# A change to a kernel

A Trainium2 kernel in Tile. Each change is traced through the code before it is run; then its result is given, and at the end why.

## The inputs

From the reference program:

~~~python
kernel_name = 'mk_gps_d1_gnn_r8_cf39e1'
~~~

The reference program's inputs, by name, type and shape:

~~~text
x: float32 [12500, 256]
src: int32 [200000]
dst: int32 [200000]
edge_weight: float32 [200000]
L0_gnn_W: float32 [256, 256]
L0_gnn_b: float32 [256]
L0_mix_Wqkv: float32 [1536, 256]
L0_mix_Wout: float32 [256, 512]
L0_mix_bout: float32 [256]
L0_ffn_gate_w: float32 [256, 8]
L0_ffn_gate_b: float32 [8]
L0_ffn_w1: float32 [8, 256, 1024]
L0_ffn_b1: float32 [8, 1024]
L0_ffn_w2: float32 [8, 1024, 256]
L0_ffn_b2: float32 [8, 256]
~~~

## The kernel

This version passes the check below. Parts that the changes do not touch are left out, as marked.

~~~python
from contextlib import ExitStack
import concourse.bass as bass
import concourse.tile as tile
from concourse import mybir
from concourse.bass import ds
from concourse._compat import with_exitstack
F32 = mybir.dt.float32
F32R = mybir.dt.float32r
BF = mybir.dt.bfloat16
I32 = mybir.dt.int32
AF = mybir.ActivationFunctionType
OP = mybir.AluOpType
# ... lines 13 to 16 left out
N, D, NE = 12500, 256, 200000
H, DH = 8, 64
E, F, CAP = 8, 1024, 1954
# ... lines 20 to 39 left out
RW = D + 4
# ... lines 41 to 44 left out
W = 4
# ... lines 46 to 48 left out
BIG = 1.0e6
FMAX = 3.4028234663852886e38
MAGIC = 12582912.0
@with_exitstack
def gps_layer(ctx: ExitStack, tc: tile.TileContext, x, src, dst, ew, gW, gb, Wqkv, Wout, bout,
              gate_w, gate_b, w1, b1, w2, b2, out):
    nc = tc.nc
    V, S, G, T, SY = nc.vector, nc.scalar, nc.gpsimd, nc.tensor, nc.sync
# ... lines 57 to 61 left out
    b1_d = dram.tile([E, 128, F // 128], F32, name="b1_d")
# ... lines 63 to 68 left out
    dif = cst.tile([128, 128], I32, name="dif")
    G.iota(dif, pattern=[[1, 128]], base=0, channel_multiplier=-1)
    ident = cst.tile([128, 128], F32, name="ident")
    V.tensor_scalar(ident, dif, 0.0, None, op0=OP.is_equal)
# ... lines 73 to 75 left out
    V.tensor_scalar(lows, dif, 0.0, None, op0=OP.is_gt)
    V.scalar_tensor_tensor(lows, identb, HOT, lows, op0=OP.mult, op1=OP.add)
    lowi = cst.tile([128, 128], BF, name="lowi")
    V.tensor_scalar(lowi, dif, 0.0, None, op0=OP.is_ge)
# ... lines 80 to 85 left out
    ut_i = cst.tile([128, CT, CT + 1], I32, name="ut_i")
    G.iota(ut_i, pattern=[[-1, CT], [1, CT + 1]], base=0, channel_multiplier=0)
    U = cst.tile([128, CT, CT + 1], BF, name="U")
    V.tensor_scalar(U, ut_i, 0.0, None, op0=OP.is_gt)
# ... lines 90 to 100 left out
    V.scalar_tensor_tensor(bhl, brow[:, 0], first, brow[:, 1], op0=OP.mult, op1=OP.add)
# ... lines 102 to 107 left out
    def split(hi, lo, v):
        S.activation(hi, v, AF.Copy)
        V.tensor_tensor(lo, v, hi, op=OP.subtract)
    def half(lo, h, l, v):
        if lo:
            V.tensor_tensor(l, v, h, op=OP.subtract)
        else:
            S.activation(h, v, AF.Copy)
    HL = ((0, 0), (0, 1), (1, 0))
    def mul3(p, lhs, rhs, first=True, last=True):
        for i, (h, k) in enumerate(HL):
            for c in range(2):
                T.matmul(p, lhs(h, c), rhs(k, c), start=(first and i == 0 and c == 0), stop=(last and i == 2 and c == 1))
    Mw = cst.tile([128, 2, 2, D], F32R, name="Mw")
    ga = ctx.enter_context(tc.tile_pool(name="ga", bufs=2))
    zr = ga.tile([128, 512], F32, name="zr", bufs=1)
    G.memset(zr, 0.0)
    def zero_fill(v):
        v = v.rearrange("a b -> (a b)").rearrange("(p q) -> p q", p=128)
        per = v.shape[1]
        for q in range(0, per, 512):
            n = min(per, q + 512) - q
            SY.dma_start(v[:, q:q + n], zr[:, :n])
            yield
# ... lines 132 to 138 left out
    with tc.tile_pool(name="ep0", bufs=1) as ep0:
        si = ep0.tile([EB, EC], I32, name="si")
        di = ep0.tile([EB, EC], I32, name="di")
# ... lines 142 to 146 left out
        V.tensor_scalar(sb, sf, 1.0 / B, -(B - 1) / (2 * B), op0=OP.mult, op1=OP.add)
        V.tensor_scalar(sb, sb, MAGIC, None, op0=OP.add)
        V.tensor_scalar(sb, sb, MAGIC, None, op0=OP.subtract)
        V.tensor_copy(sbh, sb)
        V.scalar_tensor_tensor(sf, sb, -float(B), sf, op0=OP.mult, op1=OP.add)
        V.tensor_copy(key, di)
        V.scalar_tensor_tensor(key, key, 128.0, sf, op0=OP.mult, op1=OP.add)
# ... lines 154 to 167 left out
    b1r = wp.tile([E * F // 128, 128], F32, name="b1r")
# ... lines 169 to 175 left out
    def sort_one(c):
# ... lines 177 to 179 left out
        V.tensor_tensor(d["O"], io4[:EB, None, :NS].to_broadcast([EB, 4, NS, 4]), wide(sbh[:, cs], NS),
                        op=OP.is_equal)
    def sort_hot(c):
        d = C[c]
        d["pf"] = sps.tile([NS, CT + 1], F32, name="pq")
        for t in range(CT):
            T.matmul(d["pf"], d["O"][:, t // 4, :, t % 4], U[:EB, t, :], start=(t == 0), stop=(t == CT - 1))
        d["oi"] = so.tile([NS, 1], I32, name="oi", bufs=6)
        of = so.tile([NS, 1], F32, name="of")
        V.tensor_scalar(of, cnt[:, 0:1], float(LCAP), 2.0, op0=OP.min, op1=OP.mult)
# ... lines 190 to 199 left out
    def sort_count(c, g):
        d = C[c]
        pc = d["pc", g] = sps.tile([EB, 4, NS], F32, name="pc")
        T.matmul(pc, lows[:EB, :EB], d["O"][:, g].rearrange("p s t -> p t s"), start=True, stop=False)
        for t in range(4):
            T.matmul(pc[:, t, :], d["cc"][:, 4 * g + t:4 * g + t + 1].to_broadcast([NS, EB]),
# ... lines 206 to 225 left out
    def sort_hit(c):
        d = C[c]
        d["R"] = so.tile([EB, 4, RC, 4], BF, name="R")
        V.tensor_tensor(d["R"], io4[:EB, None, :RC].to_broadcast([EB, 4, RC, 4]), wide(d["rk"], RC), op=OP.is_equal)
        d["Rm"] = so.tile([EB, 4, 4, RC, 2], F32, name="Rm")
    def sort_value(c, k):
        d = C[c]
        cs = slice(c * CT, (c + 1) * CT)
        V.tensor_tensor(d["Rm"][:, :, :, :, k], d["R"].rearrange("p g r t -> p g t r"),
                        (key, wv)[k][:, cs].rearrange("p (g t) -> p g t", t=4)[:, :, :, None].to_broadcast([EB, 4, 4, RC]),
                        op=OP.mult)
# ... lines 237 to 242 left out
    def sort_place(c, u):
# ... lines 244 to 246 left out
        for t in range(4 * u, 4 * u + 4):
            T.matmul(d["pm"], d["Of"][:, u, t % 4, :], d["Rm"][:, u, t % 4], start=(t == 0), stop=(t == CT - 1))
# ... lines 249 to 266 left out
    def sort_gen():
        for i in range(NCH + 3):
            for s, st in enumerate(STEPS):
# ... lines 270 to 272 left out
                yield (i - 2 if s >= 2 else i - 3), COST[s]
    sg = sort_gen()
    with tc.tile_pool(name="zp", bufs=2) as zp:
# ... lines 276 to 296 left out
        def ln_norm(g):
# ... lines 298 to 300 left out
            V.scalar_tensor_tensor(r[:, 1, :nb], mv.pop(g)[:, :nb, 0], -1.0, r[:, 0, :nb], op0=OP.mult, op1=OP.mult)
# ... lines 302 to 306 left out
        def ln_gen():
            ln_load(0)
            ln_load(4)
            for g in range(0, NT + 4, 4):
                if g < NT:
                    ln_stats(g)
                yield
# ... lines 314 to 317 left out
                yield
# ... lines 319 to 326 left out
        for k, _ in sg:
# ... lines 328 to 330 left out
            while lns < 58 * sdone0 / (8 * CH[1]):
# ... lines 332 to 335 left out
    at = wcst.enter_context(tc.tile_pool(name="at", bufs=2, side="right"))
# ... lines 337 to 365 left out
    def parts(k, q):
# ... lines 367 to 369 left out
        ki = ga.tile([128, GB, tb], I32, name="ki", padded_shape=[128, GB, max(TB[2] - TB[1], TB[3] - TB[2])])
        V.tensor_copy(ki[:, :ng], mt[:, :ng, :, 0])
        ds_ = ml[k, "dst", q] = ga.tile([128, GB, tb], I32, name="dsti", padded_shape=[128, GB, max(TB[2] - TB[1], TB[3] - TB[2])])
# ... lines 373 to 376 left out
    def fetch(k, i):
        b, t = divmod(i, TB[k + 1] - TB[k])
        q, j = divmod(b, GB)
# ... lines 380 to 383 left out
    def select(k, i):
        b, t = divmod(i, TB[k + 1] - TB[k])
        q, j = divmod(b, GB)
        sel[i] = ga.tile([128, B], F32, name="s1", bufs=7)
        V.tensor_scalar(sel[i], iof[:, :B], ml[k, "sl", q][:, j, t:t + 1], ml[k, "mt", q][:, j, t, 1:2],
                        op0=OP.is_equal, op1=OP.mult)
# ... lines 390 to 409 left out
    def gather(k, beside):
# ... lines 411 to 419 left out
        for i in range(nt):
            q, r = divmod(i, GB * tb)
# ... lines 422 to 430 left out
            p, t = divmod(i, 2 * tb)
# ... lines 432 to 435 left out
            T.matmul(acc[p][:, t // tb], sel.pop(i), gt.pop(i), start=(t % tb == 0), stop=(t % tb == tb - 1))
# ... lines 437 to 442 left out
    def attn_gen():
# ... lines 444 to 448 left out
        for a in range(8):
            p = aps.tile([128, 2, 128], F32, name="kvp")
            for c in range(2):
                T.matmul(p[:, c, :], wkv[:, a, c * 128:(c + 1) * 128], cent, start=True, stop=True)
            split(WkvT[:, 0, :, a * 128:(a + 1) * 128], WkvT[:, 1, :, a * 128:(a + 1) * 128], p)
            yield (440, 400, 400)
        for a in range(2):
            p = aps.tile([128, 2, 128], F32, name="kvp")
            for c in range(2):
                T.transpose(p[:, c, :], wg[:, a, c * 128:(c + 1) * 128], ident)
            split(WgT[:, 0, :, a * 128:(a + 1) * 128], WgT[:, 1, :, a * 128:(a + 1) * 128], p)
            yield (250, 400, 400)
        for a in range(4):
            p = aps.tile([128, 2, 128], F32, name="kvp")
            for c in range(2):
                T.transpose(p[:, c, :], wo[:, c, a * 128:(a + 1) * 128], ident)
            S.activation(WoT[:, a, :], p.rearrange("p a b -> p (a b)"), AF.Copy)
            yield (250, 0, 400)
        pb = aps.tile([128, 2, 128], F32, name="kvp")
        T.transpose(pb[:, 0, :64], b1r, ident[:64, :64])
        b1t = wp.tile([128, E, F // 128], F32, name="b1t")
# ... lines 470 to 474 left out
        yield (150, 300, 500)
        dots = aps.tile([128, 4, 128], F32, name="dots")
        xa, xt, sq, kv, ss = {}, {}, {}, {}, {}
        def load(b):
            xa[b] = at.tile([R, D], F32, name="xa", bufs=4)
            SY.dma_start(xa[b], xn_d[b * R:(b + 1) * R])
        def turn(b):
            p = px[b] = aps.tile([128, 2, R], F32, name="kvp") if "x" not in px else px["x"].tile(
                [128, 2, R], F32, name="py" if b % 2 else "pl")
            a = xa.pop(b)
            for c in range(2):
                T.transpose(p[:, c, :], a[:, c * 128:(c + 1) * 128], ident)
# ... lines 487 to 491 left out
        def project(b, u):
# ... lines 493 to 496 left out
            mul3(p, lambda h, c: xt[b][:, h, c, :], lambda h, c: WkvT[:, h, c, u * 512:(u + 1) * 512])
            S.activation(sq[b][:, u * 8:u * 8 + 8, :].rearrange("p a b -> p (a b)"), p, AF.Square)
            S.activation(kv[b][:, u], p, AF.Copy)
        def var(b):
            ss[b] = at.tile([R, 16], F32, name="ss")
            V.tensor_reduce(ss[b], sq.pop(b), axis=AX.X, op=OP.add)
            V.tensor_scalar(ss[b], ss[b], 1.0 / DH, EPS, op0=OP.mult, op1=OP.add)
            V.tensor_tensor(ss[b][:, :8], ss[b][:, :8], ss[b][:, 8:], op=OP.mult)
            S.activation(ss[b][:, :8], ss[b][:, :8], AF.Sqrt)
        def scale(b):
# ... lines 507 to 509 left out
            V.tensor_tensor(v, v, s[:, :8, None].to_broadcast([R, 8, DH]), op=OP.mult)
        def dot(b, hh):
            for h in hh:
                hs = slice(h * 128, h * 128 + 128)
                T.matmul(dots[:, h, :], kv[b][:, 0, hs], kv[b][:, 1, hs], start=(b == 0 and h == 0),
# ... lines 515 to 517 left out
        load(0)
        load(1)
        for i in range(NT + 3):
            if i + 2 < NT:
                load(i + 2)
            if is_tile(i):
                turn(i)
                yield (250, 0, 300)
# ... lines 526 to 529 left out
            yield (1330, 340, 1050)
# ... lines 531 to 534 left out
            yield (440, 1300, 100)
            if is_tile(i - 1):
                project(i - 1, 1)
            yield (1330, 0, 1050)
# ... lines 539 to 542 left out
            yield (440, 650, 0)
# ... lines 544 to 549 left out
        yield (0, 0, 0)
        for h in range(4):
            p = aps.tile([128, D], F32, name="kvp")
            T.matmul(p, db[:, h, :], Wq[:, h, :], start=True, stop=True)
            S.activation(Tt[:, h, :], p, AF.Copy)
            yield (440, 0, 0)
        for c in range(2):
            p = aps.tile([128, D], F32, name="kvp")
            for h in range(4):
                T.matmul(p, Tt[:, h, c * 128:(c + 1) * 128], WoT[:, h, :], start=(h == 0), stop=(h == 3))
            split(Mw[:, 0, c, :], Mw[:, 1, c, :], p)
            yield (1750, 300, 300)
# ... lines 562 to 565 left out
    def beside_sort(k, i, n):
        if i % 3 == 0:
            next(zrg, None)
        w0, w1 = left[k], left[k + 1]
        while sdone[0] < w0 + (w1 - w0) * (i + 1) / n:
            sdone[0] += 1
            spend(next(sg, (0, (0, 0, 0)))[1])
        while not ag.done and fits((1, 1, 1)):
# ... lines 574 to 581 left out
    V.tensor_scalar(ov[:, 0:1], cnt[:, 1:2], float(RC), None, op0=OP.is_gt)
    V.tensor_scalar(ov[:, 1:2], cnt[:, 0:1], float(LCAP), None, op0=OP.is_gt)
    po = sps.tile([2, NS], F32, name="pq")
    T.matmul(po, ov, ident[:NS, :NS], start=True, stop=True)
    o1 = so.tile([2, 1], F32, name="o1")
    V.tensor_reduce(o1, po, axis=AX.X, op=OP.max)
    po2 = sps.tile([1, 2], F32, name="pq")
    T.matmul(po2, o1, ident[:2, :2], start=True, stop=True)
    o2 = so.tile([1, 1], F32, name="o2")
    V.tensor_reduce(o2, po2, axis=AX.X, op=OP.max)
    bad = cst.tile([1, 1], I32, name="bad")
# ... lines 593 to 595 left out
    with tc.If(badv > 0):
        with tc.tile_pool(name="fb", bufs=1) as fb, tc.tile_pool(name="fbp", bufs=1, space=PSUM) as fbp:
# ... lines 598 to 600 left out
            with tc.For_i(0, EC) as i:
                s_i = fb.tile([EB, 1], I32, name="s_i")
                d_i = fb.tile([EB, 1], I32, name="d_i")
# ... lines 604 to 608 left out
                V.tensor_scalar(m, m, w_i, None, op0=OP.mult)
# ... lines 610 to 612 left out
                T.matmul(pe, s_f.to_broadcast([EB, EB]), ident[:EB, :EB], start=True, stop=True)
                eq = fb.tile([EB, EB], F32, name="eq")
                V.tensor_scalar(eq, pe, s_f, None, op0=OP.is_equal)
                pq = fbp.tile([EB, D], F32, name="pq")
                T.matmul(pq, eq, m, start=True, stop=True)
                low = fb.tile([EB, EB], F32, name="low")
                V.tensor_scalar(low, dif[:EB, :EB], 0.0, None, op0=OP.is_lt)
                V.tensor_tensor(low, low, eq, op=OP.mult)
                du = fb.tile([EB, 1], F32, name="du")
                V.tensor_reduce(du, low, axis=AX.X, op=OP.add)
                V.tensor_scalar(du, du, BIG, None, op0=OP.mult)
                w_x = fb.tile([EB, 1], I32, name="w_x")
# ... lines 625 to 631 left out
    cps = ctx.enter_context(tc.tile_pool(name="cps", bufs=1, space=PSUM))
# ... lines 633 to 638 left out
    V.tensor_scalar(rev, iof[:, :E], -1.0, float(E), op0=OP.mult, op1=OP.add)
    lim = rp.tile([128, E], F32, name="lim", bufs=1)
    V.tensor_scalar(lim, iof[:, :E], float(ES), float(CAP), op0=OP.mult, op1=OP.add)
    base = rp.tile([128, E], F32, name="base", bufs=1)
    V.tensor_scalar(base, iof[:, :E], float(ES), -1.0, op0=OP.mult, op1=OP.add)
# ... lines 644 to 646 left out
    V.tensor_scalar(there, tok, float(RL), None, op0=OP.is_le)
    RG = 4
    NG = -(-NT // RG)
    A = {}
# ... lines 651 to 672 left out
    def turn_h(i):
        h = A.pop(("h", i))
        p = A["ph", i] = cps.tile([128, 2, 2, R], F32, name="pl")
        for b in range(2):
            for c in range(2):
                T.transpose(p[:, b, c, :], h[:, b, c * 128:(c + 1) * 128], ident)
    def turned_h(i, lo):
        if not lo:
            A["ht", i] = rp.tile([128, 2, 2, 2, R], F32R, name="ht")
        half(lo, A["ht", i][:, 0], A["ht", i][:, 1], A["ph", i])
    def mix(i, b):
        if b == 0:
            A["py", i] = cps.tile([R, 2, D], F32, name="py")
        py = A["py", i]
        xt, ht = A["xt", i], A["ht", i]
        mul3(py[:, b], lambda h, c: xt[:, b, h, c, :], lambda h, c: Mw[:, h, c, :], last=False)
        mul3(py[:, b], lambda h, c: ht[:, h, b, c, :], lambda h, c: WgT[:, h, c, :], first=False, last=False)
        T.matmul(py[:, b], ones2[:, :R], bhl, start=False, stop=True)
    def stat(i):
# ... lines 692 to 695 left out
        V.tensor_tensor(row[:, j:j + 2, :D], A.pop(("py", i)), A.pop(("e", i)), op=OP.add)
# ... lines 697 to 711 left out
    def norm(q):
# ... lines 713 to 716 left out
        for j in range(n):
            V.tensor_scalar(nrm[:, j], row[:, j, :D], row[:, j, D:D + 1], row[:, j, D + 1:D + 2],
                            op0=OP.subtract, op1=OP.mult)
    def turn(i):
        q, j = i // 2, i % 2 * 2
        p = A["pt", i] = aps.tile([128, 2, 2, R], F32, name="dots")
        for b in range(2):
            for c in range(2):
                T.transpose(p[:, b, c, :], A["nrm", q][:, j + b, c * 128:(c + 1) * 128], ident)
# ... lines 726 to 728 left out
    def logit(i):
        pl = A["pl", i] = aps.tile([R, 2, E], F32, name="dots")
        lt = A.pop(("lt", i))
        for b in range(2):
            for c in range(2):
                T.matmul(pl[:, b], lt[:, b, c, :], gwt[:, c, :], start=(c == 0), stop=(c == 1))
# ... lines 735 to 744 left out
        V.tensor_reduce(mx, lg, axis=AX.X, op=OP.max)
        V.tensor_tensor(lg, lg, bc(mx), op=OP.subtract)
        S.activation(lg, lg, AF.Exp)
    def pick(q):
# ... lines 749 to 752 left out
        V.tensor_reduce(sm, lg, axis=AX.X, op=OP.add)
        V.reciprocal(sm, sm)
        V.tensor_tensor(lg, lg, bc(sm), op=OP.mult)
        V.tensor_reduce(pr, lg, axis=AX.X, op=OP.max)
        V.tensor_tensor(t3, lg, bc(pr), op=OP.is_equal)
        V.tensor_tensor(t3, t3, bce(rev), op=OP.mult)
        V.tensor_reduce(sm, t3, axis=AX.X, op=OP.max)
        oh = A["oh", q] = rp.tile([R, RG, E], F32, name="oh", bufs=3)
        V.tensor_tensor(oh, bce(rev), bc(sm), op=OP.is_equal)
        if q == NG - 1:
            n = nr(q)
            V.tensor_scalar(oh[:, n - 1], oh[:, n - 1], there[:R], None, op0=OP.mult)
# ... lines 765 to 769 left out
    def place(q):
        ohb = A.pop(("ohb", q))
        pp = A["pp", q] = aps.tile([R, RG + 1, E], F32, name="dots")
        T.matmul(pp, lowi[:R, :R], ohb[:, RG:], start=True, stop=False)
        for d in range(1, RG + 1):
            T.matmul(pp, onesb[:R, :R], ohb[:, RG - d:2 * RG + 1 - d], start=False, stop=(d == RG))
    def slot(q):
# ... lines 777 to 782 left out
        V.tensor_tensor(t3, t3, oh, op=OP.mult)
        V.tensor_reduce(s, t3, axis=AX.X, op=OP.add)
        V.tensor_tensor(t3, oh, bce(lim), op=OP.mult)
        V.tensor_reduce(e_, t3, axis=AX.X, op=OP.add)
        V.tensor_tensor(e_, s, e_, op=OP.is_ge)
        si = A["si", q] = rp.tile([R, RG], I32, name="rsi", bufs=3)
        V.scalar_tensor_tensor(si, e_, BIG, s, op0=OP.mult, op1=OP.add)
# ... lines 790 to 806 left out
    def row_gen():
        def ready(i):
            return kept[0] * B >= min(N, 2 * (i + 1) * R) or kept[0] == NB
        for i in range(2):
            while not ready(i):
                yield None
            load_pair(i)
            yield (0, 0, 0)
        for i in range(npair + 1):
            if i < npair:
                turn_h(i)
                yield (500, 0, 0)
                turned_h(i, False)
            if i:
                mix(i - 1, 1)
                yield (1400, 0, 600)
                if i + 1 < npair:
                    while not ready(i + 1):
                        yield None
                    load_pair(i + 1)
                q = (i - 1) // 2 - 4
                while q >= 0 and not (q in when and when[q] + LAG <= now["P"]):
                    yield None
            if i < npair:
                turned_h(i, True)
            if i:
                stat(i - 1)
                yield (0, 2100, 100)
            if i < npair:
                mix(i, 0)
                yield (1400, 600, 0)
            if i and (i % 2 == 0 or i == npair):
                while (i - 1) // 2 > fed[0] + 1:
                    yield None
# ... lines 841 to 843 left out
                yield (0, 1300, 100)
    sends = []
    due, fed = [0], [0]
    def route_gen():
        for q in range(NG):
            while normed[0] <= q:
                yield None
            for k in range(2 * q, min(2 * q + 2, npair)):
                turn(k)
                yield (500, 0, 0)
                turned(k)
                yield (0, 0, 600)
                logit(k)
                yield (120, 0, 0)
                bias(k)
            fed[0] = q + 1
            soft(q)
            yield (0, 400, 100)
            pick(q)
            yield (0, 1000, 0)
            place(q)
            yield (200, 0, 0)
            slot(q)
            yield (0, 1000, 0)
            sends.extend((q, j) for j in range(nr(q)))
    done = rp.tile([1, E], F32, name="done", bufs=1)
    V.memset(done, 0.0)
    incl = rp.tile([1, E, E], F32, name="incl", bufs=1)
    V.tensor_tensor(incl, iof[:1, :E, None].to_broadcast([1, E, E]), iof[:1, None, :E].to_broadcast([1, E, E]),
                    op=OP.is_ge)
    est = rp.tile([1, E], F32, name="est", bufs=1)
    V.tensor_scalar(est, iof[:1, :E], float(ES), -1.0, op0=OP.mult, op1=OP.add)
    def todo(counts, last):
        av, fl = rp.tile([1, E], F32, name="av"), rp.tile([1, E], F32, name="fl")
        V.tensor_tensor(av, counts, est, op=OP.subtract)
        if last:
            V.tensor_scalar(av, av, float(CAP), float(JR - 1), op0=OP.min, op1=OP.add)
        else:
            V.tensor_scalar(fl, av, float(CAP), float(JR - 1), op0=OP.is_ge, op1=OP.mult)
            V.scalar_tensor_tensor(av, av, float(CAP), fl, op0=OP.min, op1=OP.add)
        V.tensor_scalar(av, av, 1.0 / JR, -(JR - 1) / (2.0 * JR), op0=OP.mult, op1=OP.add)
        V.tensor_scalar(av, av, MAGIC, None, op0=OP.add)
        V.scalar_tensor_tensor(av, av, MAGIC, done, op0=OP.subtract, op1=OP.subtract)
        return av
    def choose(counts, n, last):
        def t(name, *sh):
            return rp.tile([1, *sh], F32, name=name)
        av = todo(counts, last)
        pr, cm, ej, tj, dj = t("pr", E), t("cm", W, E), t("ej", W), t("tj", W), t("dj", W)
        x3 = t("x3", E, E)
        w3 = t("w3", W, E)
        V.tensor_tensor(x3, incl, av[:, None, :].to_broadcast([1, E, E]), op=OP.mult)
        V.tensor_reduce(pr, x3, axis=AX.X, op=OP.add)
        jj = iof[:1, :W]
        V.tensor_tensor(cm, pr[:, None, :].to_broadcast([1, W, E]), jj[:, :, None].to_broadcast([1, W, E]), op=OP.is_le)
        V.tensor_reduce(ej, cm, axis=AX.X, op=OP.add)
        V.tensor_tensor(w3, cm, pr[:, None, :].to_broadcast([1, W, E]), op=OP.mult)
        V.tensor_reduce(tj, w3, axis=AX.X, op=OP.max)
        V.tensor_tensor(w3, ej[:, :, None].to_broadcast([1, W, E]), iof[:1, None, :E].to_broadcast([1, W, E]), op=OP.is_equal)
        V.tensor_tensor(w3, w3, done[:, None, :].to_broadcast([1, W, E]), op=OP.mult)
        V.tensor_reduce(dj, w3, axis=AX.X, op=OP.add)
        V.tensor_tensor(dj, dj, tj, op=OP.subtract)
        V.tensor_tensor(dj, dj, jj, op=OP.add)
        job = rp.tile([1, 2, W], I32, name="job", bufs=3)
        V.tensor_scalar(tj, ej, float(ES), None, op0=OP.mult)
        V.scalar_tensor_tensor(tj, dj, float(JR), tj, op0=OP.mult, op1=OP.add)
        V.tensor_scalar(job[:, 0], tj, float(NOJOB), None, op0=OP.min)
        V.tensor_scalar(job[:, 1], ej, float(E - 1), None, op0=OP.min)
        V.tensor_tensor(pr, pr, av, op=OP.subtract)
        V.tensor_scalar(pr, pr, -1.0, float(n), op0=OP.mult, op1=OP.add)
        V.tensor_scalar(pr, pr, 0.0, None, op0=OP.max)
        V.tensor_tensor(pr, pr, av, op=OP.min)
        V.tensor_tensor(done, done, pr, op=OP.add)
        spend((0, 2200, 0))
        return job
    JB = {}
    fx = {}
    def job_load(n, job, k):
        rv = nc.sync.value_load(job[0:1, 0, k:k + 1], min_val=0, max_val=NOJOB)
        ev = nc.sync.value_load(job[0:1, 1, k:k + 1], min_val=0, max_val=E - 1)
        xp = fx["pool"]
        rt = xp.tile([128, 2, RW], F32, name="rt", bufs=3)
        SY.dma_start(rt, rb_d[ds(rv, JR)].rearrange("(a p) c -> p a c", p=128))
        b1t = xp.tile([128, 8], F32, name="b1t", bufs=3)
        SY.dma_start(b1t, b1_d[ds(ev, 1)].rearrange("e p f -> p (e f)"))
        b2t = xp.tile([2, D], F32R, name="b2t", bufs=3)
        SY.dma_start(b2t.bitcast(F32), b2_d[ds(ev, 1)].rearrange("e h d -> (e h) d"))
        JB[n] = dict(rt=rt, ev=ev, b1=b1t, b2=b2t)
    def w_load(n, k, p):
        j = JB[n]
        t = j["ws", k, p] = fx["pool"].tile([128, 2, 256], F32, name="ws", bufs=6)
        if k == 1:
            SY.dma_start(t, w1[ds(j["ev"], 1), :, p * 256:p * 256 + 256].rearrange("e (a p) f -> p (e a) f", p=128))
        else:
            SY.dma_start(t, w2[ds(j["ev"], 1), p * 256:p * 256 + 256].rearrange("e (a p) d -> p (e a) d", p=128))
    def w_part(n, k, p, lo):
        j = JB[n]
        if k == 1:
            if p == 0 and not lo:
                j["w1"] = fx["pool"].tile([128, 2, 2, F], F32R, name="w1h", bufs=1)
            w = j["w1"][:, :, :, p * 256:p * 256 + 256]
        else:
            if p == 0 and not lo:
                j["w2"] = fx["pool"].tile([128, 2, 8, D], F32R, name="w2h", bufs=1)
            w = j["w2"][:, :, 2 * p:2 * p + 2]
        half(lo, w[:, 0], w[:, 1], j["ws", k, p])
    def job_norm(n):
        j = JB[n]
        rt = j["rt"]
        nrm = j["nrm"] = fx["pool"].tile([128, 2, D], F32, name="jn", bufs=1)
        for i in range(2):
            V.tensor_scalar(nrm[:, i], rt[:, i, :D], rt[:, i, D:D + 1], rt[:, i, D + 1:D + 2],
                            op0=OP.subtract, op1=OP.mult)
    def job_turn(n):
        j = JB[n]
        j["x"] = fx["pool"].tile([128, 2, 2, 2, 128], F32R, name="xe")
        p = j["px"] = cps.tile([128, 2, 2, 128], F32, name="kvp")
        for i in range(2):
            for c in range(2):
                T.transpose(p[:, c, i, :], j["nrm"][:, i, c * 128:(c + 1) * 128], ident)
    def x_part(n, lo):
        j = JB[n]
        half(lo, j["x"][:, 0], j["x"][:, 1], j["px"])
    def job_up(n, p):
        j = JB[n]
        if p == 0:
            j["h"] = fx["pool"].tile([128, 2, 8, JR], F32R, name="hT", bufs=1)
        j["ph", p] = ph = (cps if p % 2 else aps).tile([128, 2, JR], F32, name="kvp")
        for u in range(2):
            f = 2 * p + u
            mul3(ph[:, u], lambda h, c: j["w1"][:, h, c, f * 128:(f + 1) * 128],
                 lambda h, c: j["x"][:, h, c].rearrange("p i r -> p (i r)"))
    def h_part(n, p, lo):
        j = JB[n]
        fs = slice(2 * p, 2 * p + 2)
        if not lo:
            hf = j["hf", p] = fx["pool"].tile([128, 2, JR], F32, name="hf", bufs=3)
            for u in range(2):
                S.activation(hf[:, u], j["ph", p][:, u], AF.Relu, bias=j["b1"][:, 2 * p + u:2 * p + u + 1])
        half(lo, j["h"][:, 0, fs], j["h"][:, 1, fs], j["hf", p])
    def job_down(n, p):
        j = JB[n]
        if p == 0:
            j["py"] = cps.tile([128, 2, D], F32, name="jy")
        for i in range(2):
            if p == 0:
                T.matmul(j["py"][:, i], ones2, j["b2"], start=(i == 0), stop=False, skip_group_check=True)
            for f in (2 * p, 2 * p + 1):
                for h, w in HL:
                    T.matmul(j["py"][:, i], j["h"][:, h, f, i * 128:i * 128 + 128], j["w2"][:, w, f, :], start=False,
                             stop=(p == 3 and i == 1 and f == 7 and (h, w) == HL[-1]), skip_group_check=True)
    def y_part(n):
        j = JB[n]
        j["y"] = fx["pool"].tile([128, 2, D], F32, name="y", bufs=1)
        for i in range(2):
            S.activation(j["y"][:, i], j["py"][:, i], AF.Copy, scale=j["rt"][:, i, D + 2:D + 3])
# ... lines 1000 to 1021 stand in the diff
                             bounds_check=N - 1, oob_is_err=False)
        now["P"] += 1045
        if i:
            del JB[n]
# ... lines 1026 to 1031 stand in the diff
        for t in range(8 * n0 - 12, 8 * n1 + 5):
            n, s = divmod(t, 8)
            if is_job(n):
                if s < 4:
# ... lines 1036 to 1085 stand in the diff
        got = 0
        def load(n):
            nonlocal got, wave
            if n in JB:
                return True
            if n == got:
                k = n // W
                q = sent[0]
                if q < (WAVES[k] if k < len(WAVES) else NG):
                    return False
                w = min(W, NJ - n)
                wave = choose(snap[q - 1], w, q == NG)
                got += w
            job_load(n, wave, n % W)
            return True
        yield from jobs(0, NJ, load)
    streams = [Stream(f()) for f in (row_gen, route_gen, job_gen)]
    def work(limit):
        n = 0
        while n < limit and fits((1, 1, 1)):
            n += 1
            if not ag.done:
                if ag.step():
                    continue
                if ag.done:
                    wcst.close()
                    fx["stack"] = ctx.enter_context(ExitStack())
                    fx["pool"] = fx["stack"].enter_context(tc.tile_pool(name="xp", bufs=2, side="right"))
                continue
            if sends and now["P"] >= due[0]:
                send(*sends.pop(0))
                due[0] = now["P"] + 3000
            for g in streams:
                if not g.done and fits((1, 1, 1)):
                    g.step()
            return
    def beside_second(i, n):
        kept[0] = max(0, (i - 1) // (2 * (TB[3] - TB[2])) * 2)
        work(4)
    gather(2, beside_second)
    kept[0] = NB
    while sends or not all(g.done for g in streams):
        now["P"] += 1045
        work(4)
    av = todo(base[:1], True)
    nl = rp.tile([1, 1], F32, name="nl")
    V.tensor_reduce(nl, av, axis=AX.X, op=OP.add)
    V.tensor_scalar(nl, nl, 1.0 / W, (W - 1) / (2.0 * W), op0=OP.mult, op1=OP.add)
    V.tensor_scalar(nl, nl, MAGIC, None, op0=OP.add)
    nw = rp.tile([1, 1], I32, name="nw")
    V.tensor_scalar(nw, nl, MAGIC, None, op0=OP.subtract)
    nv = nc.values_load(nw[0:1, 0:1], min_val=0, max_val=E * (CAP // JR + 1) // W)
    with tc.For_i(0, nv):
        wave = choose(base[:1], W, True)
        def load(n):
            if n not in JB:
                job_load(n, wave, n)
            return True
        for _ in jobs(0, W, load):
            pass
_INS = ["x", "src", "dst", "edge_weight", "L0_gnn_W", "L0_gnn_b", "L0_mix_Wqkv", "L0_mix_Wout", "L0_mix_bout",
        "L0_ffn_gate_w", "L0_ffn_gate_b", "L0_ffn_w1", "L0_ffn_b1", "L0_ffn_w2", "L0_ffn_b2"]
def kernel(**inputs):
    import numpy as np
    import concourse.bacc as bacc
    from concourse.bass_utils import run_bass_kernel_spmd
    nc = bacc.Bacc("TRN2", target_bir_lowering=False, num_devices=1)
    arrays, args = {}, []
    for name in _INS:
        a = np.ascontiguousarray(inputs[name])
        arrays[f"in_{name}_dram"] = a
        args.append(nc.dram_tensor(f"in_{name}_dram", a.shape, mybir.dt.from_np(a.dtype), kind="ExternalInput").ap())
    args.append(nc.dram_tensor("out_0_dram", (N, D), F32, kind="ExternalOutput").ap())
    with tile.TileContext(nc) as tc:
        gps_layer(tc, *args)
    r = run_bass_kernel_spmd(nc, [arrays], core_ids=[0])
    return r.results[0]["out_0_dram"]
~~~

## The check

Each version is built for the chip and then run in the instruction-level simulator with its race detector on. The run must end, and the outputs must be finite and agree with the reference within bounds. A version can fail by a data race, a semaphore race, a deadlock, NaN or inf, wrong values, a read of memory that it has not written, or a refusal by the build. The simulator fills memory that was never written with NaN and refuses most reads of bytes that still belong to an earlier tile. Tile gives a tile its slot at its first write; tiles of one tag take their slots in the order in which the code first writes them, while other ready work may be reordered; a deadlock over slots is found when the kernel is built.

## Change 1, to the kernel above

~~~diff
--- before.py
+++ after.py
@@ -1000,22 +1000,23 @@
     def job_out(n, i):
         j = JB[n]
         xp = fx["pool"]
-        y, rt = j["y"][:, i], j["rt"][:, i]
+        y, rt = j["y"], j["rt"]
         if i == 0:
-            j["u"] = xp.tile([128, 2, D], F32, name="u", bufs=1)
+            u = j["u"] = xp.tile([128, 2, D], F32, name="u", bufs=1)
+            v = xp.tile([128, 2, D], F32, name="v", bufs=1)
+            V.tensor_scalar(u, y, FMAX, 1.0e4, op0=OP.is_gt, op1=OP.mult)
+            V.tensor_scalar(v, y, -FMAX, -1.0e4, op0=OP.is_lt, op1=OP.mult)
+            V.tensor_tensor(u, u, v, op=OP.add)
             j["tj"] = xp.tile([128, 2], I32, name="tj")
             ti = xp.tile([128, 2], F32, name="ti")
-            V.tensor_scalar(ti, j["rt"][:, :, D + 3], 0.0, BIG, op0=OP.is_equal, op1=OP.mult)
-            V.scalar_tensor_tensor(j["tj"], j["rt"][:, :, D + 3], -1.0, ti, op0=OP.add, op1=OP.add)
-        u = j["u"][:, i]
-        V.tensor_scalar(u, y, FMAX, 1.0e4, op0=OP.is_gt, op1=OP.mult)
-        v = xp.tile([128, D], F32, name="v", bufs=1)
-        V.tensor_scalar(v, y, -FMAX, -1.0e4, op0=OP.is_lt, op1=OP.mult)
-        V.tensor_tensor(u, u, v, op=OP.add)
-        fin = xp.tile([128, D], I32, name="v", bufs=1)
+            V.tensor_scalar(ti, rt[:, :, D + 3], 0.0, BIG, op0=OP.is_equal, op1=OP.mult)
+            V.scalar_tensor_tensor(j["tj"], rt[:, :, D + 3], -1.0, ti, op0=OP.add, op1=OP.add)
+            return
+        u = j["u"]
+        fin = xp.tile([128, 2, D], I32, name="v", bufs=1)
         V.tensor_scalar(fin, y, 0.0, 0.0, op0=OP.mult, op1=OP.is_equal)
         V.copy_predicated(u, fin, y)
-        V.tensor_tensor(u, u, rt[:, :D], op=OP.add)
+        V.tensor_tensor(u, u, rt[:, :, :D], op=OP.add)
     def job_put(n, i):
         j = JB[n]
         G.indirect_dma_start(out=out, out_offset=Off(ap=j["tj"][:, i:i + 1], axis=0), in_=j["u"][:, i], in_offset=None,
@@ -1026,6 +1027,16 @@
     def jobs(n0, n1, load):
         def is_job(n):
             return n0 <= n < n1
+        def w_parts(t):
+            n, s = divmod(t, 8)
+            l = []
+            if s >= 4:
+                l.append((n + 1, 1, s - 4))
+            if s >= 5:
+                l.append((n + 1, 2, s - 5))
+            if s == 0:
+                l.append((n, 2, 3))
+            return [w for w in l if is_job(w[0])]
         while not load(n0):
             yield None
         yield (0, 0, 0)
@@ -1036,50 +1047,38 @@
                     job_up(n, s)
                 else:
                     job_down(n, s - 4)
-            if s == 4 and is_job(n + 1):
-                job_norm(n + 1)
             if s == 5 and is_job(n + 1):
                 job_turn(n + 1)
-            m, r = divmod(t - 1, 8)
-            if r < 4 and is_job(m):
-                w_part(m, 2, r, True)
-            if r >= 4 and is_job(m + 1):
-                w_part(m + 1, 1, r - 4, True)
             if s == 7 and is_job(n + 1):
                 x_part(n + 1, True)
             m, r = divmod(t - 2, 8)
             if r < 4 and is_job(m):
                 h_part(m, r, True)
-            last = n == n1
-            if s in (1, 3) and n - 2 in JB:
-                for i in range(2) if last else (s == 3,):
-                    job_put(n - 2, int(i))
-            if last and s in (1, 2) or not last and s in (4, 7) and is_job(n - 1):
-                job_out(n - 1, int(s in (2, 7)))
-            if last and s in (3, 4):
+            for m, k, p in w_parts(t - 1):
+                w_part(m, k, p, True)
+            if s in (1, 2) and is_job(n - 1):
+                job_out(n - 1, s - 1)
+            if s in (3, 4) and is_job(n - 1):
                 job_put(n - 1, s - 3)
-            yield (1400, 1300, 0)
-            if s < 4 and is_job(n):
-                w_part(n, 2, s, False)
-            if s >= 4 and is_job(n + 1):
-                w_part(n + 1, 1, s - 4, False)
-            if s == 6 and is_job(n + 1):
-                x_part(n + 1, False)
+            if s == 4 and is_job(n + 1):
+                job_norm(n + 1)
+            yield (1400, 1500, 0)
             m, r = divmod(t - 1, 8)
             if r < 4 and is_job(m):
                 h_part(m, r, False)
             if s == 0 and is_job(n - 1):
                 y_part(n - 1)
+            if s == 6 and is_job(n + 1):
+                x_part(n + 1, False)
+            for m, k, p in w_parts(t):
+                w_part(m, k, p, False)
             if s == 7 and is_job(n + 2):
                 load(n + 2)
-            m, r = divmod(t + 4, 8)
-            if r < 4 and is_job(m):
-                w_load(m, 2, r)
-            if r >= 4 and is_job(m + 1):
-                while not load(m + 1):
+            for m, k, p in w_parts(t + 4):
+                while not load(m):
                     yield None
-                w_load(m + 1, 1, r - 4)
-            yield (0, 0, 1350)
+                w_load(m, k, p)
+            yield (0, 0, 1300)
     NJ = W * len(WAVES) + WEND
     def job_gen():
         wave = None
~~~

### Trace

1. The hunks, in order.
- `job_out`: works on the whole `[128, 2, D]` of `y`, `u`, `rt`. Call i=0 builds `u`, `v`, `tj`; call i=1 builds `fin` and finishes `u`. Tag "v" (bufs=1) grows from `[128, D]` to `[128, 2, D]`.
- `w_parts(t)`: new schedule for weight pieces; touches tags "ws" (bufs=6), "w1h" and "w2h" (bufs=1).
- Loop body: `job_norm` moves to the end of the first half of s=4; low `w_part` follows `h_part`; `job_out` at s=1,2, `job_put` at s=3,4; second half reordered; `w_load` for `w_parts(t + 4)`; cost tuples change.

2. Schedule with t = 8n+s. `w_parts` gives s=0: w2(n) p3; s=4: w1(n+1) p0; s=5: w1 p1, w2(n+1) p0; s=6: w1 p2, w2 p1; s=7: w1 p3, w2 p2. High split runs in the second half of t (ScalarE), low split in the first half of t+1 (VectorE), load in the second half of t-4. First trips, n0=0, t from -12: t=-8 loads `w_parts(-4)` = (0,1,0); t=-7 loads (0,1,1),(0,2,0); t=-6 (0,1,2),(0,2,1); t=-5 (0,1,3),(0,2,2); t=-4 loads `w_parts(0)` = (0,2,3). Every piece is loaded four steps before its high split, so `j["ws", k, p]` exists.

3. Are w1 pieces ready? w1(n) p3 high is at 8n-1, low at the first half of 8n, after `job_up(n, 0)`, which reads columns 0:256 only. `job_up(n, 3)` at 8n+3 reads p3, written by then. The w1 timing equals the old one.

4. The "w2h" slot. `w_part` takes a new tile at `if p == 0 and not lo: j["w2"] = ...tile(..., name="w2h", bufs=1)`. Formerly w2(n+1) p0 high came at 8(n+1), after `job_down(n, 3)` at 8n+7. Now it is written at the second half of 8n+5. The tile w2(n) is still read by `job_down(n, 2)` at 8n+6 and `job_down(n, 3)` at 8n+7 through `j["w2"][:, w, f, :]` of job n's own dict. So data stay distinct by name, and the `S.activation` writing w2(n+1) p0 must wait for the single slot until `job_down(n, 3)` has finished. Question: does `job_down(n, 2..3)` depend on anything that must follow that waiting write?

5. Dependences of `job_down(n, 2)` and `(n, 3)`.
- `j["h"]` high: `h_part(n, r, False)` at t-1 = 8n+r, last at the second half of 8n+4, before 8n+5. Low: t-2 = 8n+r, last in the first half of 8n+5, before the waiting write.
- w2(n) p3: high at 8n, low at 8n+1. p2: 8n-1 and 8n.
- `j["b2"]`: loaded in `job_load(n)` long before. `j["py"]` ("jy"): first written at 8n+4, after `y_part(n - 1)` at 8n.
- On TensorE between: `job_turn(n + 1)` at s=5, in code before the waiting write. It needs `nrm` from s=4 and a "kvp" slot of `cps`, last held by `ph` of `job_up(n, 3)`, released by the Relu at 8n+4.
All producers stand earlier in code than the waiting write, and no ScalarE or VectorE work after it feeds `job_down(n, 2..3)`. Even in strict code order on every engine, TensorE reaches the end of `job_down(n, 3)` within the job stream.

6. Other streams interleave at the yields: `row_gen` and `route_gen` place TensorE work (`mix`, `logit`) that needs ScalarE copies written after the waiting write, and ahead of `job_down(n, 2)` in code. Tile gives the slot at the first write and may reorder other ready work, so the unslotted write does not hold these copies. Within a tag the order of first writes binds. Tags first written after the wait include "xe" (`x_part(n + 1, False)` at s=6, before `w_part` in that half, bufs=2) and, from the next s=0, "ws"; "w1h" is already taken at s=4. None is needed by `job_down(n)`. No cycle follows from this, though the margin rests on that reordering.

7. The "ws" count, bufs=6. Loads per step (`w_parts(t + 4)`): s=0 one (A: w1 p0), s=1 two (B: w1 p1, C: w2 p0), s=2 two (D: w1 p2, E: w2 p1), s=3 two (F: w1 p3, G: w2 p2), s=4 one (H: w2(n+1) p3). Releases at the low split: A at s=5, B and C at s=6, D and E at s=7, F and G at next s=0, H at next s=1. In code terms G is the seventh live tile at s=3 (previous H released at s=1), so seven or eight want six slots. G waits for A, H for B. A's release needs `w1h(n+1)`, whose slot needs `job_up(n, 3)` finished; that needs `x(n)` and w1(n), independent of G and H. B's release needs A's tile only. Next-round A' and B' wait for two of C, D, E, F; C needs `job_down(n, 3)`, which needs the previous H (w2(n) p3), loaded earlier. Each wait points to an earlier-loaded piece.

8. A blocked load on the sync queue. G (s=3) waits for A's low split (s=5), which needs `job_up(n, 3)` and VectorE work ahead in code: `job_norm(n + 1)` at s=4 needs `rt(n+1)`, loaded by `load(n + 2)` at s=7 of n-1 or by `while not load(m)` at s=0, both before G. The wait resolves.

9. `job_out`. `y_part(n - 1)` at the second half of s=0 writes both halves of `y`; `job_out(n - 1, 0)` at s=1 reads whole `y`. `v` and `fin` share tag "v" with bufs=1: `v` is last read by `V.tensor_tensor(u, u, v, op=OP.add)` at s=1, `fin` first written at s=2. `u`, `fin`, `y` are all contiguous `[128, 2, 256]`, start at partition 0. `rt[:, :, :D]` is a strided 3-D SBUF operand with row 260, inside its partition. Each element gets the same arithmetic as before. `rt` is in SBUF, bufs=3, and is released earlier than before.

10. `job_put(n - 1, 0)` at s=3 and `(n - 1, 1)` at s=4 follow `job_out(.., 1)` at s=2; `tj` written at s=1. `del JB[n]` occurs at i=1, s=4, after the last use. Last trip: range ends at 8·n1+4, so s=0..4 of n=n1 cover `y_part`, both `job_out`, both `job_put` of n1-1. Inside the loop `load` tests `n in JB` only for n+1, n+2, never for a deleted job. `u` (bufs=1) of the next job waits for the scatter of four steps earlier.

11. `job_norm(n + 1)` still falls at s=4, before `job_turn` at s=5. `x_part` high s=6, low s=7, unchanged. Inside `tc.For_i` only the job stream runs, so step 5 covers it; for job 0 "w2h" is free.

12. Space: tag "v" grows from 1024 to 2048 bytes per partition. The pool totals are in lines left out, so no sum is formed. No PSUM tile is added. No explicit waits are removed.

13. Weighing. Data flow and values are unchanged. The riskiest new access is the early first write of `w2h(n+1)` at s=5 into a one-slot tag, combined with up to eight "ws" tiles on six slots; a deadlock at build is the possible failure. It is closed by `h_part(m, r, True)` for r=3 and the (n, 2, 3) piece standing before that write, so `job_down(n, 3)` needs nothing behind it. The forecast is a pass, with deadlock as the remaining risk and the extra 1 KiB as a smaller one.

Verdict before the run: it passes the check (chance of passing: 62 in 100).

### Result

The version deadlocked.

~~~text
DeadlockException: Deadlock detected!
Tile w2h_28831 (needed by I-28832, InstActivation from kernel.py::115) is waiting for a slot of tag 'w2h' (without tag= or offset=, a tile's tag is its name) of pool 'xp' (bufs=1); all of that tag's slots are held by w2h_27986.
Tile g_28980 (needed by I-28983, InstDMACopy from kernel.py::381) is waiting for a slot of tag 'g' (without tag= or offset=, a tile's tag is its name) of pool 'ga' (bufs=12); all of that tag's slots are held by g_28729, g_28751, g_28772, g_28807, g_28821, g_28833, g_28862, g_28877, g_28905, g_28913, g_28949, g_28958.
If the tiles on a line above must be live at the same time, raise bufs= for their tag or give some of them another tag.
  line 1158, in kernel: with tile.TileContext(nc) as tc:
~~~

## Trying a fix

The `S.activation` of `half` needs w2h_28831, while w2h_27986 holds the only "w2h" slot. `w_parts` brings this about by `if s >= 5`: it puts the high split of w2(n+1) piece 0 at s=5. `job_down(n, 2)` and `job_down(n, 3)`, at s=6 and s=7, still read the old tile. The row and route streams place matmuls between them that need later ScalarE copies. Likely these wait behind the blocked activation and hold back `job_down`, so step 6 leaned on reordering that did not come. The twelve held slots of g_28980's tag are then likely gather matmuls stuck in the same queue. The repair must put the new tile's first write after `job_down(n, 3)`. It should also end the eight-on-six "ws" load. Two "w2h" buffers would cost 16 KiB per partition.

~~~diff
--- before.py
+++ after.py
@@ -1033,8 +1033,8 @@
             if s >= 4:
                 l.append((n + 1, 1, s - 4))
-            if s >= 5:
-                l.append((n + 1, 2, s - 5))
-            if s == 0:
-                l.append((n, 2, 3))
+            if s == 7:
+                l.append((n + 1, 2, 0))
+            if s < 3:
+                l.append((n, 2, s + 1))
             return [w for w in l if is_job(w[0])]
         while not load(n0):
~~~

Piece 0 of w2(n+1) is now split in the second half of s=7, after `job_down(n, 3)`; pieces 1 to 3 follow at s=0 to 2, low halves by s=3, before their reads at s=4 to 7. A "ws" tile lives across five load steps, which hold at most six pieces, so six slots suffice. No tile is added. The remaining risks are a second slot wait hidden by this one and the doubled "v" tag; both look small. Chance of passing: 85 in 100.

The patched version passed the check.

The run confirms that moving the w2 splits two steps later ends the deadlock; which queue held `job_down` back stays a guess, since line 381, which the message names for the "g" tile, and parts of `gather` are left out. The patched version was not run on a chip. The patch cures the fault. It gives up two of the change's three steps of earlier w2 splitting. It also lowers the "ws" peak from eight to six, which no run tested alone. "w1h" needs no mending: its first write at s=4 follows `job_up(n, 3)`. Moving the write is not the only possible repair, as "must" above has it: the message also offers a larger `bufs=`. A second "w2h" buffer would add 16 KiB per partition, 32 KiB for the two, and no run tried it.

## Why change 1 failed

The deciding rule comes from the message: tiles of one tag that are live together need as many slots. With bufs=1, all uses of the holder have to be reachable without anything that waits for the next tile's first write. The original kernel kept to this: it first wrote "w2h" at s=0, after the previous job's last `job_down`.

On a chip. The build stops while the instructions are being ordered, so no program exists and nothing reaches a chip.

The trace in hindsight. Step 4 found the right wait, and step 6 closed it wrongly: "Tile gives the slot at the first write and may reorder other ready work, so the unslotted write does not hold these copies." That reordering may happen was taken as a guarantee that it breaks the cycle. Step 5's strict-order argument covered the job stream alone, and step 13 called the risk closed on it although other work is interleaved.

Step 6 listed `row_gen` and `route_gen` but never visited `gather(2, beside_second)`. Its `work(4)` steps the streams from inside the gather loop, whose matmuls also need `select` on VectorE.

Step 7's count of eight "ws" tiles on six slots is right, and the message does not name "ws"; the patched version needs six at most. Step 10's "four steps earlier" is five (s=4 to the next s=1).

To carry over. When a schedule change moves a tile's first write earlier, find the tile whose slot it takes; with bufs=1 this is the tag's current holder. Check that every reader of that tile stands before the write in the code, or needs nothing that waits for the write. If readers come later and other streams interleave work between, do not count on reordering to free the slot.
